# A change to a kernel

A Trainium2 kernel in Tile. Each change is traced through the code before it is run; then its result is given, and at the end why.

## The inputs

From the reference program:

~~~python
kernel_name = 'mk_flamingo_gated_d1_seqx_r4_b0d138'
~~~

The reference program's inputs, by name, type and shape:

~~~text
x: float32 [2, 512, 1024]
ctx_4096: float32 [2, 1024, 1024]
g_xattn: float32 [1]
g_ffn: float32 [1]
L0_xattn_x1_scale: float32 [1]
L0_xattn_x1_zp: float32 [1]
L0_xattn_x2_scale: float32 [1]
L0_xattn_x2_zp: float32 [1]
L0_ffn_gate_t: int32 [3584, 1024]
L0_ffn_up_t: int32 [3584, 1024]
L0_ffn_down_t: int32 [1024, 3584]
L0_ffn_gate_s: float32 [3584]
L0_ffn_up_s: float32 [3584]
L0_ffn_down_s: float32 [1024]
~~~

## The kernel

This version passes the check below.

~~~python
from contextlib import ExitStack
import concourse.bass as bass
import concourse.tile as tile
from concourse import bass_isa, mybir
from concourse.bass import ts
from concourse.masks import make_identity
from concourse._compat import with_exitstack
F32 = mybir.dt.float32
F16 = mybir.dt.float16
I16 = mybir.dt.int16
I32 = mybir.dt.int32
AF = mybir.ActivationFunctionType
ALU = mybir.AluOpType
PSUM = bass.MemoryType.PSUM
P = 128
B, S, H, FF = 2, 512, 1024, 3584
KC = H // P
KH = KC // 2
NFC = FF // P
NP = NFC // 2
NT = S // P
NH = H // 512
GROUP = 2
GROUPS = (((0, 1, 2, 3),), ((0, 1), (2, 3)))
LN1 = ("vgvg", "gvgv")
LN2 = ("vgvg", "aaaa")
BANKS = {"ps": 5, "po": 3}
UNITS = {"d2": 10, "hc": 16, "s2": 5, "t2": 12}
NPRE = 3
QMAX = 255.0
MAGIC = 12582912.0
CS = 32.0
EPS = 1e-5
XS = 256.0
@with_exitstack
def tile_flamingo_gated(
    ctx: ExitStack,
    tc: tile.TileContext,
    x: bass.AP,
    ctx_in: bass.AP,
    scal: bass.AP,
    gu_t: bass.AP,
    down_t: bass.AP,
    gu_s: bass.AP,
    down_s: bass.AP,
    out: bass.AP,
):
    nc = tc.nc
    const = ctx.enter_context(tc.tile_pool(name="const", bufs=1))
    main = ExitStack()
    blk = main.enter_context(tc.tile_pool(name="blk", bufs=B * NT))
    xp = main.enter_context(tc.tile_pool(name="xp", bufs=1))
    wp = main.enter_context(tc.tile_pool(name="wp", bufs=3))
    up_ = main.enter_context(tc.tile_pool(name="up", bufs=1))
    ps = main.enter_context(tc.tile_pool(name="ps", bufs=1, space=PSUM))
    drp = ctx.enter_context(tc.tile_pool(name="drp", bufs=1, space=bass.MemoryType.DRAM))
    x2d = drp.tile([B, S, H], F32, tag="x2d", name="x2d")
    def bank(name, shape=(P, 512), dtype=F32, tag="ps"):
        return ps.tile(list(shape), dtype, tag=tag, name=name, bufs=BANKS[tag])
    def unit(name, shape=(P, 512), dtype=F32, tag="t2"):
        return up_.tile(list(shape), dtype, tag=tag, name=name, bufs=UNITS[tag])
    sc = const.tile([P, 6], F32, tag="sc", name="sc")
    nc.sync.dma_start(out=sc, in_=scal.partition_broadcast(P))
    ep_pool = tc.tile_pool(name="ep", bufs=4)
    ep = ep_pool.__enter__()
    xt, cr = [], {}
    for b in range(B):
        for i in range(NT):
            t = blk.tile([P, H], F32, tag="blk", name=f"x{b}_{i}")
            nc.sync.dma_start(out=t, in_=x[b, ts(i, P), :])
            xt.append(t)
        for k in range(KC):
            t = ep.tile([P, H], F32, tag="cr", name=f"cr_{b}_{k}", bufs=9)
            last = nc.sync.dma_start(out=t, in_=ctx_in[b, ts(k, P), :])
            cr[b, k] = t
    ident = const.tile([P, P], F32, tag="ident", name="ident")
    make_identity(nc, ident)
    ident_h = const.tile([P, P], F16, tag="identh", name="ident_h")
    nc.vector.tensor_copy(ident_h, ident)
    ones_h = const.tile([P, P], F16, tag="onesh", name="ones_h")
    nc.vector.memset(ones_h, 1.0)
    warm = const.tile([P, 1], F32, tag="warm", name="warm")
    nc.vector.memset(warm, 1.0)
    tg = const.tile([P, 2], F32, tag="tg", name="tg")
    nc.scalar.activation(tg, sc[:, 0:2], AF.Tanh)
    nc.scalar.activation(warm, warm, AF.Sqrt)
    rs, zp, nzr, nd = [], [], [], []
    for j in range(2):
        s_j, z_j = sc[:, 2 + 2 * j : 3 + 2 * j], sc[:, 3 + 2 * j : 4 + 2 * j]
        r = const.tile([P, 1], F32, tag=f"rs{j}", name=f"rs{j}")
        nc.vector.reciprocal(r, s_j)
        zc = const.tile([P, 1], F32, tag=f"zc{j}", name=f"zc{j}")
        nc.vector.tensor_scalar(zc, z_j, 0.0, QMAX, ALU.max, ALU.min)
        mz = const.tile([P, 1], F32, tag=f"mz{j}", name=f"mz{j}")
        nc.vector.tensor_scalar(mz, zc, MAGIC, None, ALU.add)
        nz = const.tile([P, 1], F32, tag=f"nz{j}", name=f"nz{j}")
        nc.vector.tensor_scalar(nz, mz, MAGIC, -1.0, ALU.subtract, ALU.mult)
        n = const.tile([P, 1], F32, tag=f"nd{j}", name=f"nd{j}")
        nc.vector.scalar_tensor_tensor(n, nz, -1.0, z_j, ALU.mult, ALU.subtract)
        rs.append(r)
        zp.append(z_j)
        nzr.append(nz)
        nd.append(n)
    dl = const.tile([P, 2, P], F16, tag="dl", name="dl")
    nds = const.tile([P, 2], F32, tag="nds", name="nds")
    nc.vector.tensor_scalar(nds[:, 0:1], nd[0], 1.0 / CS, None, ALU.mult)
    nc.vector.tensor_scalar(dl[:, 0, :], ones_h, nds[:, 0:1], None, ALU.mult)
    nc.vector.tensor_sub(nds[:, 1:2], nds[:, 0:1], dl[:, 0, 0:1])
    nc.vector.tensor_scalar(dl[:, 1, :], ones_h, nds[:, 1:2], None, ALU.mult)
    nkd1 = const.tile([P, 1], F32, tag="nkd1", name="nkd1")
    nc.vector.tensor_scalar(nkd1, nd[0], float(H), None, ALU.mult)
    coef = const.tile([P, 1], F32, tag="coef", name="coef")
    nc.vector.tensor_mul(coef, sc[:, 2:3], sc[:, 4:5])
    nc.vector.tensor_mul(coef, coef, tg[:, 0:1])
    nd1c = const.tile([P, 1], F32, tag="nd1c", name="nd1c")
    nc.vector.tensor_mul(nd1c, nd[1], coef)
    rowc = const.tile([P, B * NT], F32, tag="rowc", name="rowc")
    X = {}
    stats = const.tile([P, 288], F32, tag="stats", name="stats")
    free = iter(range(288))
    def small(n=1):
        c = [next(free) for _ in range(n)]
        return stats[:, c[0] : c[-1] + 1]
    def rstd_of(v, scale):
        n = v.shape[1]
        r, e, a = small(n), small(n), small(n)
        nc.scalar.activation(r, v, AF.Sqrt)
        nc.vector.reciprocal(r, r)
        nc.vector.tensor_mul(e, r, r)
        nc.vector.tensor_mul(e, e, v)
        nc.vector.tensor_scalar(e, e, 0.5, 1.5, ALU.mult, ALU.subtract)
        nc.vector.scalar_tensor_tensor(a, e, -scale, r, ALU.mult, ALU.mult)
        return a
    marks = {}
    def quantize(c, src, n):
        q = c.bitcast(I16)
        nc.scalar.activation(q, src, AF.Relu, bias=zp[n], scale=rs[n])
        nc.vector.tensor_scalar(c, q, QMAX, nzr[n], ALU.min, ALU.add)
    def quant_rows(b):
        pool, tag = ((xp, "X0"), (wp, "w8"))[b]
        mv = small(2 * NT)
        for i in range(NT):
            st = small(6 * NH)
            for h in range(NH):
                nc.vector.bn_stats(st[:, ts(h, 6)], xt[b * NT + i][:, ts(h, 512)])
            nc.vector.bn_aggr(mv[:, ts(i, 2)], st)
        mv = mv.rearrange("p (i t) -> p i t", t=2)
        mean, v, nm = small(NT), small(NT), small(NT)
        nc.vector.tensor_scalar(v, mv[:, :, 1], EPS, None, ALU.add)
        nc.vector.tensor_copy(mean, mv[:, :, 0])
        a = rstd_of(v, 1.0)
        nc.vector.scalar_tensor_tensor(nm, mean, -1.0, a, ALU.mult, ALU.mult)
        for i in range(NT):
            xi, ai, ni = xt[b * NT + i], a[:, i : i + 1], nm[:, i : i + 1]
            if i % 2 == 0:
                yy = wp.tile([P, 2, H], F32, tag="w8", name=f"y_{b}{i}")
            y = yy[:, i % 2, :]
            if LN1[b][i] == "v":
                nc.vector.tensor_scalar(
                    y, xi, mean[:, i : i + 1], ai, ALU.subtract, ALU.mult
                )
            elif LN1[b][i] == "g":
                nc.gpsimd.tensor_scalar(y, xi, ai, ni, ALU.mult, ALU.add)
            else:
                nc.scalar.activation(y, xi, AF.Identity, bias=ni, scale=ai)
            c1 = unit(f"c1_{b}{i}", (P, H), F16, tag="hc")
            quantize(c1, y, 0)
            if i == 0:
                c1T = pool.tile([P, NT, KC, P], F16, tag=tag, name=f"c1T_{b}")
            t = c1T[:, i]
            if b == 0:
                tr = bank(f"tr_{b}{i}", (P, KC, P), F16)
                for k in range(KC):
                    nc.tensor.transpose(tr[:, k, :], c1[:, ts(k, P)], ident_h)
                nc.vector.tensor_copy(t, tr)
            else:
                nc.sync.dma_start(out=t, in_=c1, transpose=True)
        return [c1T[:, i] for i in range(NT)]
    def quant_ctx(b):
        c2s = []
        for k in range(KC):
            c2 = unit(f"c2_{b}{k}", (P, H), F16, tag=("d2", "t2")[b])
            quantize(c2, cr[b, k], 1)
            c2s.append(c2)
        return c2s
    def attention(b, c1T, c2s):
        sb = [bank(f"s_{b}_{h}", tag="po") for h in range(NH)]
        pa = {}
        together = range((3, 2)[b])
        def mm(i, h, k):
            if k == 0:
                pa[i, h] = bank(
                    f"pa_{b}_{i}_{h}", tag="ps" if i < 2 or (i, h) == (2, 0) else "po"
                )
            nc.tensor.matmul(
                pa[i, h], c1T[i][:, k, :], c2s[k][:, ts(h, 512)],
                start=k == 0, stop=False,
            )
        for k in range(KC):
            for h in range(NH):
                nc.tensor.matmul(
                    sb[h], ident_h, c2s[k][:, ts(h, 512)],
                    start=k == 0, stop=k == KC - 1,
                )
            for i in together:
                for h in range(NH):
                    mm(i, h, k)
        s = ep.tile([P, NH, 512], F16, tag="s", name=f"s_{b}", bufs=1)
        for h in range(NH):
            nc.scalar.activation(s[:, h, :], sb[h], AF.Copy, scale=CS)
        sums = []
        for i in range(NT):
            xi = xt[b * NT + i]
            sm = small(NH)
            for h in range(NH):
                if i not in together:
                    for k in range(KC):
                        mm(i, h, k)
                for part in range(2):
                    nc.tensor.matmul(
                        pa[i, h], dl[:, part, :], s[:, h, :],
                        start=False, stop=part == 1,
                    )
                nc.vector.scalar_tensor_tensor(
                    xi[:, ts(h, 512)], pa[i, h], coef, xi[:, ts(h, 512)],
                    ALU.mult, ALU.add, accum_out=sm[:, h : h + 1],
                )
            nc.scalar.dma_start(out=x2d[b, ts(i, P), :], in_=xi)
            sums.append(sm)
        return sums
    def row_sums(b, c1T):
        pr = bank(f"pr_{b}", (P, NT), tag="po")
        for i in range(NT):
            for k in range(KC):
                nc.tensor.matmul(
                    pr[:, i : i + 1], c1T[i][:, k, :], ones_h[:, 0:1],
                    start=k == 0, stop=k == KC - 1,
                )
        nc.vector.tensor_scalar(
            rowc[:, ts(b, NT)], pr, nkd1, nd1c, ALU.add, ALU.mult
        )
    def normalize(b, tiles, sums):
        n = len(tiles)
        nm, ss, v = small(n), small(n), small(n)
        for j, i in enumerate(tiles):
            nj = nm[:, j : j + 1]
            nc.vector.tensor_scalar(
                nj, sums[i][:, 0:1], sums[i][:, 1:2], -1.0 / H, ALU.add, ALU.mult
            )
            nc.scalar.activation(
                junk, xt[b * NT + i], AF.Square, bias=nj, accum_out=ss[:, j : j + 1]
            )
        nc.vector.tensor_scalar(v, ss, 1.0 / H, EPS, ALU.mult, ALU.add)
        a = rstd_of(v, XS)
        na = small(n)
        nc.vector.tensor_mul(na, nm, a)
        for j, i in enumerate(tiles):
            xi = xt[b * NT + i]
            aj, nj = a[:, j : j + 1], nm[:, j : j + 1]
            eng = LN2[b][i]
            if eng == "a":
                marks["norm"] = nc.scalar.activation(
                    xi, xi, AF.Identity, bias=na[:, j : j + 1], scale=aj
                )
            else:
                (nc.vector if eng == "v" else nc.gpsimd).tensor_scalar(
                    xi, xi, nj, aj, ALU.add, ALU.mult
                )
    def split(dst, src, eng=None, pool=False):
        if pool:
            nc.gpsimd.tensor_scalar(dst[:, 0, :], src, 1.0, 0.0, ALU.mult, ALU.add)
        else:
            nc.scalar.copy(dst[:, 0, :], src)
        return (eng or nc.vector).tensor_sub(dst[:, 1, :], src, dst[:, 0, :])
    gus = const.tile([P, 2, NFC], F32, tag="gus", name="gus")
    dsb = const.tile([P, H], F32, tag="dsb", name="dsb")
    junk = ep.tile([P, H], F16, tag="junk", name="junk", bufs=1)
    c1T0 = quant_rows(0)
    c2s0 = quant_ctx(0)
    c1T1 = quant_rows(1)
    c2s1 = quant_ctx(1)
    sums0 = attention(0, c1T0, c2s0)
    x0 = [xp.tile([P, 2, KH, S], F16, tag=f"X{h}", name=f"X{h}") for h in range(2)]
    X["11"] = lambda part, k: x0[0][:, part, k, :]
    X["21"] = lambda part, k: x0[1][:, part, k, :]
    for g in GROUPS[0]:
        normalize(0, g, sums0)
    for i in range(NT):
        xn = xt[i]
        for half in range(2):
            hl = unit(f"hl{half}_{i}", (P, 2, 512), F16, tag="s2")
            marks["hl", half, i] = split(
                hl, xn[:, ts(half, 512)], (nc.vector, nc.gpsimd)[half], half == 1
            )
            nc.sync.dma_start(
                out=x0[half][:, :, :, ts(i, P)].rearrange("p a k s -> p (a k) s"),
                in_=hl.rearrange("p a h -> p (a h)"), transpose=True,
            )
    row_sums(0, c1T0)
    sums1 = attention(1, c1T1, c2s1)
    row_sums(1, c1T1)
    for dst, src in ((gus, gu_s), (dsb, down_s.partition_broadcast(P))):
        with tc.issue_after(last.ins):
            nc.sync.dma_start(out=dst, in_=src)
    m = const.tile([P, NFC], F32, tag="m", name="m")
    nc.vector.tensor_mul(m, gus[:, 0, :], gus[:, 1, :])
    mm = const.tile([P, 1], F32, tag="mm", name="mm")
    nc.vector.tensor_reduce(
        mm, m, mybir.AxisListType.X, ALU.max, apply_absolute_value=True
    )
    ma = const.tile([P, 1], F32, tag="ma", name="ma")
    nc.gpsimd.partition_all_reduce(ma, mm, P, bass_isa.ReduceOp.max)
    nc.vector.tensor_scalar(ma, ma, 1e-30, 256.0, ALU.max, ALU.mult)
    mp = const.tile([P, 1], I32, tag="mp", name="mp")
    nc.vector.tensor_scalar(
        mp, ma.bitcast(I32), 0x7F800000, None, ALU.bitwise_and
    )
    ihs = mp.bitcast(F32)
    hs = const.tile([P, 1], F32, tag="hs", name="hs")
    nc.vector.reciprocal(hs, ihs)
    nc.vector.tensor_scalar(gus[:, 0, :], gus[:, 0, :], 1.0 / XS, None, ALU.mult)
    nc.vector.tensor_scalar(gus[:, 1, :], gus[:, 1, :], hs, 1.0 / XS, ALU.mult, ALU.mult)
    nc.vector.tensor_scalar(dsb, dsb, tg[:, 1:2], ihs, ALU.mult, ALU.mult)
    W, SW, D, HC, HF, early = {}, {}, {}, {}, {}, {}
    seen_bits = const.tile([P, 512], I32, tag="bits", name="seen_bits")
    nc.vector.memset(seen_bits, 0)
    def load(p):
        w = wp.tile([P, 2, KC, 2 * P], F16, tag="w8", name=f"w_{p}")
        nc.gpsimd.dma_start(out=w, in_=gu_t[p])
        W[p] = w
    def load_down(p):
        D[p] = [unit(f"d_{p}_{t}", (P, 2, 512), F16, tag="d2") for t in range(2)]
        for t in range(2):
            nc.gpsimd.dma_start(
                out=D[p][t].rearrange("p a h -> p (a h)"), in_=down_t[p, :, t, :]
            )
    def combine(p):
        w = W[p]
        lo, hi = slice(0, KH), slice(KH, KC)
        a11, a12 = w[:, :, lo, :P], w[:, :, hi, :P]
        a21, a22 = w[:, :, lo, P:], w[:, :, hi, P:]
        s = [unit(f"s_{p}_{n}", (P, 2, KH, P), F16, tag="s2") for n in range(4)]
        nc.vector.tensor_add(s[0], a21, a22)
        nc.vector.tensor_sub(s[1], s[0], a11)
        nc.vector.tensor_sub(s[2], a11, a21)
        nc.vector.tensor_sub(s[3], a12, s[1])
        SW[p] = s
    def look_up(p):
        look([W[p][:, j, ts(h, KH), :] for j in range(2) for h in range(2)])
    def combine_down(p):
        d0, d1 = D[p][:2]
        e = [unit(f"e_{p}_{n}", (P, 2, 512), F16, tag="d2") for n in range(2)]
        nc.vector.tensor_sub(e[0][:, 0], d0[:, 1], d0[:, 0])
        nc.vector.tensor_sub(e[0][:, 1], d1[:, 1], e[0][:, 0])
        nc.vector.tensor_sub(e[1][:, 0], d1[:, 1], d0[:, 1])
        nc.vector.tensor_sub(e[1][:, 1], d1[:, 0], e[0][:, 1])
        D[p] += e
        look([d0, d1])
    def look(tiles):
        for t in tiles:
            t = t.bitcast(I32)
            o = seen_bits
            if len(t.shape) == 3:
                o = o.rearrange("p (a b) -> p a b", a=t.shape[1])
            nc.vector.tensor_tensor(o, o, t, ALU.bitwise_or)
    def product(pp, wsel, n, first):
        for k in range(KH):
            for part in range(2):
                nc.tensor.matmul(
                    pp, wsel(k), X[n](part, k),
                    start=first and k == 0 and part == 0,
                    stop=k == KH - 1 and part == 1,
                    skip_group_check=not first,
                )
    def w_of(p, j, half, t):
        return lambda k: W[p][:, j, half * KH + k, ts(t, P)]
    def s_of(p, n, j):
        return lambda k: SW[p][n][:, j, k, :]
    def finish(p, t, b, gate, up):
        c = 2 * p + t
        sg = unit(f"h_{c}_{b}")
        nc.scalar.activation(sg, gate, AF.Silu, scale=gus[:, 0, c : c + 1])
        nc.vector.scalar_tensor_tensor(
            sg, up, gus[:, 1, c : c + 1], sg, ALU.mult, ALU.mult
        )
        HF[p, b, t] = sg
        return sg
    def parts(p, n, src, eng=None):
        HC[p, n] = unit(f"hc{n}_{p}", (P, 2, 512), F16, tag="hc")
        split(HC[p, n], src, eng)
    def ffn_first(p):
        a, c11 = [], []
        pre = "po" if p < NPRE else "ps"
        pp = [bank(f"P_{p}_{j}", tag=pre) for j in range(2)]
        for j in range(2):
            product(pp[j], w_of(p, j, 0, 0), "11", True)
            t = unit(f"a_{p}_{j}", tag="hc" if p < NPRE else "t2")
            nc.scalar.copy(t, pp[j])
            a.append(t)
        for j in range(2):
            q = bank(f"Q_{p}_{j}", tag=pre)
            product(q, w_of(p, j, 1, 0), "21", True)
            t = unit(f"c11_{p}_{j}")
            nc.vector.tensor_add(t, q, a[j])
            c11.append(t)
        early[p] = (a, pp, c11)
        if p >= NPRE:
            first_hidden(p)
    def first_hidden(p):
        parts(p, "11", finish(p, 0, 0, *early[p][2]))
    def ffn_rest(p):
        a, pp, _ = early[p]
        apart = p < NPRE
        if apart:
            with tc.issue_after(marks["norm"].ins):
                first_hidden(p)
            pp = [bank(f"P2_{p}_{j}") for j in range(2)]
        u2, u3, rr, c22, c12 = [], [], [], [], []
        def snap(src, j, nm):
            t = unit(f"{nm}_{p}_{j}")
            if apart:
                nc.vector.tensor_add(t, src, a[j])
            else:
                nc.scalar.copy(t, src)
            return t
        for j in range(2):
            product(pp[j], s_of(p, 1, j), "t2", apart)
            u2.append(snap(pp[j], j, "u2"))
        for j in range(2):
            r = bank(f"R_{p}_{j}")
            product(r, s_of(p, 0, j), "t1", True)
            rr.append(r)
        for j in range(2):
            product(pp[j], s_of(p, 2, j), "t3", False)
            u3 = snap(pp[j], j, "u3")
            t = unit(f"c22_{p}_{j}")
            nc.vector.tensor_add(t, rr[j], u3)
            c22.append(t)
        h11 = finish(p, 1, 1, *c22)
        parts(p, "22", h11)
        for j in range(2):
            product(rr[j], s_of(p, 3, j), "22", False)
            t = unit(f"c12_{p}_{j}")
            nc.vector.tensor_add(t, rr[j], u2[j])
            c12.append(t)
        h10 = finish(p, 0, 1, *c12)
        h00 = HF[p, 0, 0]
        s1 = unit(f"s1_{p}")
        nc.vector.tensor_add(s1, h10, h11)
        s2 = unit(f"s2_{p}")
        nc.vector.tensor_sub(s2, s1, h00)
        parts(p, "s2", s2)
        parts(p, "s1", s1)
        s3 = unit(f"s3_{p}")
        nc.gpsimd.tensor_sub(s3, h00, h10)
        parts(p, "s3", s3)
        c21 = []
        for j in range(2):
            product(pp[j], w_of(p, j, 1, 1), "t4", False)
            c21.append(snap(pp[j], j, "c21") if apart else pp[j])
        h01 = finish(p, 1, 0, *c21)
        parts(p, "12", h01)
        s4 = unit(f"s4_{p}")
        nc.vector.tensor_sub(s4, h01, s2)
        parts(p, "s4", s4)
    acc = [None] * (B * NT)
    def down(pairs, first, last):
        if first:
            for b in range(B):
                for i in range(NT):
                    acc[b * NT + i] = blk.tile([P, H], F32, tag="blk", name=f"acc{b}_{i}")
        def mm(pp, hn, t, h, i, start):
            for p in pairs:
                for part in range(2):
                    nc.tensor.matmul(
                        pp, HC[p, hn][:, part, :][:, ts(i, P)], D[p][t][:, h, :],
                        start=start and p == pairs[0] and part == 0,
                        stop=p == pairs[-1] and part == 1,
                        skip_group_check=not start,
                    )
        seen = set()
        def add(pp, b, h, i):
            a = acc[b * NT + i][:, ts(h, 512)]
            if first and (b, h, i) not in seen:
                nc.scalar.copy(a, pp)
            else:
                nc.vector.tensor_add(a, pp, a)
            seen.add((b, h, i))
        if not last:
            for i in range(NT):
                pp = bank(f"dp_{pairs[0]}_{i}", tag="po")
                mm(pp, "11", 0, 0, i, True)
                add(pp, 0, 0, i)
                q = bank(f"dq_{pairs[0]}_{i}", tag="po")
                mm(q, "12", 1, 0, i, True)
                add(q, 0, 0, i)
                mm(pp, "s2", 2, 1, i, False)
                add(pp, 0, 1, i)
                r = bank(f"dr_{pairs[0]}_{i}", tag="po")
                mm(r, "s1", 2, 0, i, True)
                add(r, 1, 1, i)
                mm(pp, "s3", 3, 0, i, False)
                add(pp, 1, 1, i)
                mm(r, "s4", 1, 1, i, False)
                add(r, 0, 1, i)
                mm(pp, "22", 3, 1, i, False)
                add(pp, 1, 0, i)
            return
        for i in range(NT):
            for b in range(B):
                n = b * NT + i
                for h in range(NH):
                    x2 = unit(f"xr_{n}_{h}", tag="s2")
                    nc.sync.dma_start(out=x2, in_=x2d[b, ts(i, P), ts(h, 512)])
                    ah = acc[n][:, ts(h, 512)]
                    nc.gpsimd.tensor_mul(ah, ah, dsb[:, ts(h, 512)])
                    nc.vector.scalar_tensor_tensor(
                        ah, x2, rowc[:, n : n + 1], ah, ALU.add, ALU.add
                    )
        def copy(pp, i, n):
            t = unit(f"o{n}_{i}")
            nc.scalar.copy(t, pp)
            return t
        def put_out(pp, b, h, i, t=None):
            if t is None:
                t = unit(f"o_{b}_{h}_{i}")
                nc.vector.tensor_mul(t, pp, dsb[:, ts(h, 512)])
            else:
                nc.vector.tensor_add(t, pp, t)
                nc.vector.tensor_mul(t, t, dsb[:, ts(h, 512)])
            eng = nc.vector if i == NT - 1 else nc.gpsimd
            eng.tensor_add(t, t, acc[b * NT + i][:, ts(h, 512)])
            nc.sync.dma_start(out=out[b, ts(i, P), ts(h, 512)], in_=t)
        two = (0, 1)
        pp = {i: bank(f"dp_l_{i}", tag="po") for i in two}
        r = {i: bank(f"dr_l_{i}") for i in two}
        a, u2, u3 = {}, {}, {}
        for i in two:
            mm(pp[i], "11", 0, 0, i, True)
            a[i] = copy(pp[i], i, "a")
        for i in two:
            mm(r[i], "s1", 2, 0, i, True)
        for i in two:
            mm(pp[i], "s2", 2, 1, i, False)
            u2[i] = copy(pp[i], i, "u2")
        for i in two:
            mm(pp[i], "s3", 3, 0, i, False)
            u3[i] = copy(pp[i], i, "u3")
            put_out(r[i], 1, 1, i, u3[i])
        for i in two:
            q = bank(f"dq_l_{i}")
            mm(q, "12", 1, 0, i, True)
            put_out(q, 0, 0, i, a[i])
        for i in two:
            mm(r[i], "s4", 1, 1, i, False)
            put_out(r[i], 0, 1, i, u2[i])
        for i in two:
            mm(pp[i], "22", 3, 1, i, False)
            put_out(pp[i], 1, 0, i)
        for i in range(2, NT):
            pp = bank(f"dp_l_{i}", tag="po")
            mm(pp, "11", 0, 0, i, True)
            a = copy(pp, i, "a")
            q = bank(f"dq_l_{i}")
            mm(q, "12", 1, 0, i, True)
            put_out(q, 0, 0, i, a)
            mm(pp, "s2", 2, 1, i, False)
            u2 = copy(pp, i, "u2")
            r = bank(f"dr_l_{i}")
            mm(r, "s1", 2, 0, i, True)
            mm(pp, "s3", 3, 0, i, False)
            u3 = copy(pp, i, "u3")
            put_out(r, 1, 1, i, u3)
            mm(r, "s4", 1, 1, i, False)
            put_out(r, 0, 1, i, u2)
            mm(pp, "22", 3, 1, i, False)
            put_out(pp, 1, 0, i)
    ep_pool.__exit__(None, None, None)
    xl = main.enter_context(tc.tile_pool(name="xl", bufs=1, reuse_waits="tile"))
    xc = {}
    for n in ("t2", "t1", "t3", "t4", "22"):
        xc[n] = xl.tile([P, 2, KH, S], F16, tag=f"X{n}", name=f"X{n}")
        X[n] = lambda part, k, t=xc[n]: t[:, part, k, :]
    for g in GROUPS[1]:
        normalize(1, g, sums1)
    zs, ys = xt[:NT], xt[NT:]
    def put(n, i, src, eng=None):
        hl = unit(f"hl{n}_{i}", (P, 2, 512), F16)
        split(hl, src, eng)
        nc.sync.dma_start(
            out=xc[n][:, :, :, ts(i, P)].rearrange("p a k s -> p (a k) s"),
            in_=hl.rearrange("p a h -> p (a h)"), transpose=True,
        )
    tt = {}
    def difference(n, i, a, b, eng):
        tt[n, i] = unit(f"{n}_{i}", tag="d2")
        marks[n] = eng.tensor_sub(tt[n, i], a, b)
    lo, hi = slice(0, 512), slice(512, H)
    for i in range(NT):
        difference("t1", i, ys[i][:, lo], zs[i][:, lo], nc.vector)
        difference("t2", i, ys[i][:, hi], tt["t1", i], nc.vector)
        put("t2", i, tt["t2", i])
    for i in range(NT):
        put("t1", i, tt["t1", i])
    for p, mk in zip(range(NPRE), (marks["hl", 1, i] for i in (0, 1, 3))):
        with tc.issue_after(mk.ins):
            load(p)
        ffn_first(p)
    for i in range(NT):
        difference("t3", i, ys[i][:, hi], ys[i][:, lo], nc.gpsimd)
        put("t3", i, tt["t3", i], nc.gpsimd)
    for i in range(NT):
        put("22", i, ys[i][:, hi], nc.gpsimd)
    for i in range(NT):
        difference("t4", i, zs[i][:, hi], tt["t2", i], nc.vector)
        put("t4", i, tt["t4", i])
    groups = [list(range(p, min(p + GROUP, NP))) for p in range(0, NP, GROUP)]
    for p in range(NP):
        if p >= NPRE:
            load(p)
        combine(p)
        if p >= NPRE:
            look_up(p)
            ffn_first(p)
        else:
            with tc.issue_after(marks["t4"].ins):
                look_up(p)
        if p % GROUP == 0 and p > 0:
            down(groups[p // GROUP - 1], p == GROUP, False)
        load_down(p)
        ffn_rest(p)
        combine_down(p)
    nc.vector.tensor_scalar(seen_bits, seen_bits, 0x40004000, None, ALU.bitwise_and)
    wide = const.tile([P, 1], I32, tag="wide", name="wide")
    nc.vector.tensor_reduce(wide, seen_bits, mybir.AxisListType.X, ALU.max)
    wide_f = const.tile([P, 1], F32, tag="widef", name="wide_f")
    nc.vector.tensor_copy(wide_f, wide)
    wide_a = const.tile([P, 1], F32, tag="widea", name="wide_a")
    nc.gpsimd.partition_all_reduce(wide_a, wide_f, P, bass_isa.ReduceOp.max)
    nc.vector.tensor_scalar(wide, wide_a, 1.0, None, ALU.min)
    down(groups[-1], len(groups) == 1, True)
    main.close()
    flag = nc.values_load(
        wide[0:1, 0:1], min_val=0, max_val=1,
        skip_runtime_bounds_check_because="it is 0 or 1",
    )
    with tc.If(flag != 0):
        ffn_of_any_integers(
            tc, x2d, rowc, gu_t, down_t, gus, dsb, ident, out
        )
def ffn_of_any_integers(tc, x2d, rowc, gu_t, down_t, gus, dsb, ident, out):
    nc = tc.nc
    GQ = 7
    with ExitStack() as ctx:
        xs = ctx.enter_context(tc.tile_pool(name="fx", bufs=1))
        sm = ctx.enter_context(tc.tile_pool(name="fsm", bufs=2))
        wf = ctx.enter_context(tc.tile_pool(name="fw", bufs=2))
        hp = ctx.enter_context(tc.tile_pool(name="fh", bufs=GQ + 1))
        dp = ctx.enter_context(tc.tile_pool(name="fd", bufs=GQ))
        ep = ctx.enter_context(tc.tile_pool(name="fe", bufs=2))
        ps = ctx.enter_context(tc.tile_pool(name="fps", bufs=2, space=PSUM))
        xnT = [
            xs.tile([P, KC, S], F32, tag=f"xnT{b}", name=f"xnT{b}") for b in range(B)
        ]
        xt = []
        for n in range(B * NT):
            b, i = n // NT, n % NT
            t = xs.tile([P, H], F32, tag=f"x{n}", name=f"fx{n}")
            nc.sync.dma_start(out=t, in_=x2d[b, ts(i, P), :])
            nc.vector.tensor_scalar(t, t, rowc[:, n : n + 1], None, ALU.add)
            xt.append(t)
            st = sm.tile([P, NH, 6], F32, tag="st", name=f"fst{n}")
            for h in range(NH):
                nc.vector.bn_stats(st[:, h, :], t[:, ts(h, 512)])
            mv = sm.tile([P, 2], F32, tag="mv", name=f"fmv{n}")
            nc.vector.bn_aggr(mv, st.rearrange("p a b -> p (a b)"))
            v = sm.tile([P, 1], F32, tag="v", name=f"fv{n}")
            nc.vector.tensor_scalar(v, mv[:, 1:2], EPS, None, ALU.add)
            r = sm.tile([P, 1], F32, tag="r", name=f"fr{n}")
            nc.scalar.activation(r, v, AF.Sqrt)
            nc.vector.reciprocal(r, r)
            e = sm.tile([P, 1], F32, tag="e", name=f"fe{n}")
            nc.vector.tensor_scalar(e, r, r, v, ALU.mult, ALU.mult)
            nc.vector.tensor_scalar(e, e, 0.5, 1.5, ALU.mult, ALU.subtract)
            nc.vector.tensor_scalar(e, e, r, -XS, ALU.mult, ALU.mult)
            y = ep.tile([P, H], F32, tag="y", name=f"fy{n}")
            nc.vector.tensor_scalar(y, t, mv[:, 0:1], e, ALU.subtract, ALU.mult)
            for g in range(KC // 4):
                tr = ps.tile([P, 4, P], F32, tag="a", name=f"ftr{n}_{g}")
                for k in range(4):
                    nc.tensor.transpose(tr[:, k, :], y[:, ts(4 * g + k, P)], ident)
                nc.scalar.copy(xnT[b][:, 4 * g : 4 * g + 4, ts(i, P)], tr)
        for q in range(0, NFC, GQ):
            hs, ds = [], []
            for c in range(q, q + GQ):
                p, t = c // 2, c % 2
                w = wf.tile([P, 2, KC, P], F32, tag="w", name=f"fw{c}")
                for j in range(2):
                    nc.gpsimd.dma_start(out=w[:, j], in_=gu_t[p][:, j, :, ts(t, P)])
                d = dp.tile([P, H], F32, tag="d", name=f"fd{c}")
                nc.gpsimd.dma_start(out=d, in_=down_t[p, :, t, :])
                h = hp.tile([P, B * S], F32, tag="h", name=f"fh{c}")
                for b in range(B):
                    pp = [
                        ps.tile([P, S], F32, tag="ab"[j], name=f"fp{c}_{b}_{j}")
                        for j in range(2)
                    ]
                    for j in range(2):
                        for k in range(KC):
                            nc.tensor.matmul(
                                pp[j], w[:, j, k, :], xnT[b][:, k, :],
                                start=k == 0, stop=k == KC - 1,
                            )
                    sg = ep.tile([P, S], F32, tag="sg", name=f"fsg{c}_{b}")
                    nc.scalar.activation(
                        sg, pp[0], AF.Silu, scale=gus[:, 0, c : c + 1]
                    )
                    nc.vector.scalar_tensor_tensor(
                        h[:, ts(b, S)], pp[1], gus[:, 1, c : c + 1], sg,
                        ALU.mult, ALU.mult,
                    )
                hs.append(h)
                ds.append(d)
            for n in range(B * NT):
                for hh in range(NH):
                    po = ps.tile([P, 512], F32, tag="c", name=f"fo{q}_{n}_{hh}")
                    for m in range(GQ):
                        nc.tensor.matmul(
                            po, hs[m][:, ts(n, P)], ds[m][:, ts(hh, 512)],
                            start=m == 0, stop=m == GQ - 1,
                        )
                    o = ep.tile([P, 512], F32, tag="o", name=f"fot{q}_{n}_{hh}")
                    nc.vector.tensor_mul(o, po, dsb[:, ts(hh, 512)])
                    x_ = xt[n][:, ts(hh, 512)]
                    nc.vector.tensor_add(x_, x_, o)
                if q == NFC - GQ:
                    nc.sync.dma_start(out=out[n // NT, ts(n % NT, P), :], in_=xt[n])
def kernel(**inputs):
    import numpy as np
    import concourse.bacc as bacc
    from concourse.bass_utils import run_bass_kernel_spmd
    a = {k: np.asarray(v) for k, v in inputs.items()}
    def by_hidden(w):
        return w.reshape(NP, 2 * P, KC, P).transpose(0, 3, 2, 1)
    arrays = {
        "x_dram": np.ascontiguousarray(a["x"]),
        "ctx_dram": np.ascontiguousarray(a["ctx_4096"]),
        "scal_dram": np.concatenate(
            [
                a[n].reshape(1)
                for n in (
                    "g_xattn", "g_ffn",
                    "L0_xattn_x1_scale", "L0_xattn_x1_zp",
                    "L0_xattn_x2_scale", "L0_xattn_x2_zp",
                )
            ]
        ),
        "gu_dram": np.ascontiguousarray(
            np.stack(
                [by_hidden(a["L0_ffn_gate_t"]), by_hidden(a["L0_ffn_up_t"])], axis=2
            )
        ),
        "down_dram": np.ascontiguousarray(
            a["L0_ffn_down_t"].T.reshape(NP, 2, P, H).transpose(0, 2, 1, 3)
        ),
        "gus_dram": np.ascontiguousarray(
            np.stack(
                [
                    a["L0_ffn_gate_s"].reshape(NFC, P).T,
                    a["L0_ffn_up_s"].reshape(NFC, P).T,
                ],
                axis=1,
            )
        ),
        "ds_dram": np.ascontiguousarray(a["L0_ffn_down_s"]),
    }
    nc = bacc.Bacc("TRN2", target_bir_lowering=False, num_devices=1)
    args = [
        nc.dram_tensor(n, v.shape, mybir.dt.from_np(v.dtype), kind="ExternalInput").ap()
        for n, v in arrays.items()
    ]
    out = nc.dram_tensor("out_dram", (B, S, H), F32, kind="ExternalOutput").ap()
    with tile.TileContext(nc, schedule_with_timeline_sim=True) as tc:
        tile_flamingo_gated(tc, *args, out)
    r = run_bass_kernel_spmd(nc, [arrays], core_ids=[0])
    return r.results[0]["out_dram"]
~~~

## The check

Each version is built for the chip and then run in the instruction-level simulator with its race detector on. The run must end, and the outputs must be finite and agree with the reference within bounds. A version can fail by a data race, a semaphore race, a deadlock, NaN or inf, wrong values, a read of memory that it has not written, or a refusal by the build. The simulator fills memory that was never written with NaN and refuses most reads of bytes that still belong to an earlier tile. Tile gives a tile its slot at its first write; tiles of one tag take their slots in the order in which the code first writes them, while other ready work may be reordered; a deadlock over slots is found when the kernel is built.

## Change 1, to the kernel above

~~~diff
--- before.py
+++ after.py
@@ -82,8 +82,9 @@
     warm = const.tile([P, 1], F32, tag="warm", name="warm")
     nc.vector.memset(warm, 1.0)
     tg = const.tile([P, 2], F32, tag="tg", name="tg")
-    nc.scalar.activation(tg, sc[:, 0:2], AF.Tanh)
-    nc.scalar.activation(warm, warm, AF.Sqrt)
+    ins = nc.scalar.activation(tg, sc[:, 0:2], AF.Tanh)
+    with tc.issue_after(ins.ins):
+        nc.scalar.activation(warm, warm, AF.Sqrt)
     rs, zp, nzr, nd = [], [], [], []
     for j in range(2):
         s_j, z_j = sc[:, 2 + 2 * j : 3 + 2 * j], sc[:, 3 + 2 * j : 4 + 2 * j]
@@ -394,7 +395,7 @@
         pp = [bank(f"P_{p}_{j}", tag=pre) for j in range(2)]
         for j in range(2):
             product(pp[j], w_of(p, j, 0, 0), "11", True)
-            t = unit(f"a_{p}_{j}", tag="hc" if p < NPRE else "t2")
+            t = unit(f"a_{p}_{j}", tag="d2" if p < NPRE else "t2")
             nc.scalar.copy(t, pp[j])
             a.append(t)
         for j in range(2):
@@ -585,7 +586,7 @@
         normalize(1, g, sums1)
     zs, ys = xt[:NT], xt[NT:]
     def put(n, i, src, eng=None):
-        hl = unit(f"hl{n}_{i}", (P, 2, 512), F16)
+        hl = unit(f"hl{n}_{i}", (P, 2, 512), F16, tag="hc")
         split(hl, src, eng)
         nc.sync.dma_start(
             out=xc[n][:, :, :, ts(i, P)].rearrange("p a k s -> p (a k) s"),
~~~

### Trace

1. Hunks in order.
   - Hunk one binds the Tanh activation to `ins` and traces the `warm` Sqrt inside `tc.issue_after(ins.ins)`. It touches `tg`, `warm` and the ScalarE order.
   - Hunk two moves `a_{p}_{j}` for p < NPRE = 3 from tag `hc` (16 slots) to tag `d2` (10 slots), which is six tiles.
   - Hunk three moves the `hl` tiles of `put` from the default tag `t2` (12 slots) to `hc` (16 slots), which is 5 names × 4 = 20 tiles.

2. Hunk one. Does the new edge close a cycle? Tanh reads `sc`, written by the first DMA, and Sqrt reads `warm`, written by a memset. Both sit on ScalarE, and the edge runs from earlier code to later code. Tanh depends on nothing that Sqrt produces, so no cycle arises. The name `ins` is not used elsewhere in the function body.

3. Sizes. `a` is (P, 512) F32 = 2048 bytes per partition. The `d2` tiles are (P, 2, 512) F16 = 2048, (P, H) F16 = 2048 or (P, 512) F32 = 2048. `hl` is 2048 and `hc` tiles are 2048. Slot sizes do not grow, and the `UNITS` counts are unchanged, so space is the same.

4. Hunk three, tag `hc`. The first-write order is now c1 ×8, then hl for t2, t1, t3, 22 and t4 (20 tiles), then the `parts` tiles, seven per p. Each c1 is freed by its transposes (PE for b = 0, DMA for b = 1). Each hl is freed by its own transposing DMA into `xc[n]`, which needs no later `hc` tile. The `parts` tiles of p = 0 are first written in `ffn_rest(0)`, the first of them through `first_hidden(0)`, and come after all hl. A group then holds 14 of 16. At p = 2, `down(groups[0], ...)` is written before `ffn_rest(2)`, so those 14 are released by earlier code. This tag makes progress.

5. Hunk two, tag `d2`. First writes in code order:
   - c2_00 to c2_07 (8 tiles);
   - t1_0, t2_0, ..., t1_3, t2_3 (8 tiles);
   - a_0_0, a_0_1, a_1_0, a_1_1, a_2_0, a_2_1 (6 tiles, from `ffn_first(p)` in the loop over `range(NPRE)`);
   - t3_0 to t3_3, then t4_0 to t4_3, then d_0_0 and the rest.

6. Releases. The c2 tiles of b = 0 end with `attention(0, ...)`. Each t1_i is read by `difference("t2", i, ys[i][:, hi], tt["t1", i], ...)` and by `put("t1", i, tt["t1", i])`, both written before the `ffn_first` loop, so it is freed. Each t2_i is read by `put("t2", ...)` and again by `difference("t4", i, zs[i][:, hi], tt["t2", i], nc.vector)`, so it lives until t4_i has been written.

7. How long does `a` live? `early[p] = (a, pp, c11)` hands it to `ffn_rest(p)`, where `apart` is true for p = 0, 1, 2. There `snap` does `nc.vector.tensor_add(t, src, a[j])` for u2, u3 and lastly c21. The c21 call follows `product(pp[j], w_of(p, j, 1, 1), "t4", False)`. That product reads `X["t4"]`, filled by `put("t4", i, tt["t4", i])`. So all six `a` tiles live until t4_0 to t4_3 exist.

8. Count by hand after a_2_1 is written, with every c2 and t1 freed: t2_0 to t2_3 hold 4 slots and the six `a` tiles hold 6, so 10 of 10 are taken. The next tile of the tag is t3_0. It needs a slot from either a t2_i, freed only by t4_i, or an `a`, freed only after t4 is complete. t4_0 is itself a `d2` tile queued behind t3_0 to t3_3.

9. Can reordering escape? Tiles of the tag are first written in code order, so t3_0 cannot take a slot ahead of the `a` tiles. Even if t4_0 were tried first, its own write needs a free slot before t2_0 is released, and none is free. The PE and DVE work that could still run needs t3 or t4 data before it frees anything in `d2`. Before the change, the four t2 tiles with the t3 tiles passing through left at least two free slots; the six `a` tiles sat in `hc`.

10. Weighing. Hunks one and three close. Hunk two leaves a circular wait over slots: t3_0 waits on `a` or t2, and both wait on t4_i, which waits on a `d2` slot. It holds on every schedule and is found when the kernel is built, before any value, race or NaN could appear. The forecast is a deadlock.

Verdict before the run: it deadlocks (chance of passing: 3 in 100).

### Result

The version deadlocked.

~~~text
DeadlockException: Deadlock detected!
Tile w_3_1689 (needed by I-1690, InstDMACopy from kernel.py::330) is waiting for a slot of tag 'w8' of pool 'wp' (bufs=3); all of that tag's slots are held by w_0_820, w_1_866, w_2_912.
Tile t3_0_958 (needed by I-959, InstTensorTensor from kernel.py::598) is waiting for a slot of tag 'd2' of pool 'up' (bufs=10); all of that tag's slots are held by a_0_0_832, a_0_1_842, a_1_0_878, a_1_1_888, a_2_0_924, a_2_1_934, t2_0_774, t2_1_782, t2_2_790, t2_3_798.
Tile s_1_3_1194 (needed by I-1198, InstTensorTensor from kernel.py::347) is waiting for a slot of tag 's2' of pool 'up' (bufs=5); all of that tag's slots are held by s_0_2_1024, s_0_3_1025, s_1_0_1191, s_1_1_1192, s_1_2_1193.
Tile P2_1_1_1214 (needed by I-1225, InstMatmult from kernel.py::370) is waiting for a slot of tag 'ps' of pool 'ps' (bufs=5); all of that tag's slots are held by P2_0_0_1044, P2_0_1_1045, P2_1_0_1213, R_0_0_1066, R_0_1_1075.
If the tiles on a line above must be live at the same time, raise bufs= for their tag or give some of them another tag.
  line 784, in kernel: with tile.TileContext(nc, schedule_with_timeline_sim=True) as tc:
~~~

## Why change 1 failed

Another version passed the same check. Against the failing version:

~~~diff
--- before.py
+++ after.py
@@ -592,29 +592,26 @@
             out=xc[n][:, :, :, ts(i, P)].rearrange("p a k s -> p (a k) s"),
             in_=hl.rearrange("p a h -> p (a h)"), transpose=True,
         )
-    tt = {}
-    def difference(n, i, a, b, eng):
-        tt[n, i] = unit(f"{n}_{i}", tag="d2")
-        marks[n] = eng.tensor_sub(tt[n, i], a, b)
     lo, hi = slice(0, 512), slice(512, H)
+    t2 = [unit(f"t2_{i}", tag="d2") for i in range(NT)]
     for i in range(NT):
-        difference("t1", i, ys[i][:, lo], zs[i][:, lo], nc.vector)
-        difference("t2", i, ys[i][:, hi], tt["t1", i], nc.vector)
-        put("t2", i, tt["t2", i])
+        nc.vector.tensor_sub(zs[i][:, lo], ys[i][:, lo], zs[i][:, lo])
+        nc.vector.tensor_sub(t2[i], ys[i][:, hi], zs[i][:, lo])
+        put("t2", i, t2[i])
     for i in range(NT):
-        put("t1", i, tt["t1", i])
+        put("t1", i, zs[i][:, lo])
     for p, mk in zip(range(NPRE), (marks["hl", 1, i] for i in (0, 1, 3))):
         with tc.issue_after(mk.ins):
             load(p)
         ffn_first(p)
     for i in range(NT):
-        difference("t3", i, ys[i][:, hi], ys[i][:, lo], nc.gpsimd)
-        put("t3", i, tt["t3", i], nc.gpsimd)
+        nc.gpsimd.tensor_sub(ys[i][:, lo], ys[i][:, hi], ys[i][:, lo])
+        put("t3", i, ys[i][:, lo], nc.gpsimd)
     for i in range(NT):
         put("22", i, ys[i][:, hi], nc.gpsimd)
     for i in range(NT):
-        difference("t4", i, zs[i][:, hi], tt["t2", i], nc.vector)
-        put("t4", i, tt["t4", i])
+        marks["t4"] = nc.vector.tensor_sub(zs[i][:, hi], zs[i][:, hi], t2[i])
+        put("t4", i, zs[i][:, hi])
     groups = [list(range(p, min(p + GROUP, NP))) for p in range(0, NP, GROUP)]
     for p in range(NP):
         if p >= NPRE:
~~~

The `d2` tag has 10 slots. `t = unit(f"a_{p}_{j}", tag="d2" if p < NPRE else "t2")` puts six `a` tiles there, and they are first written before `t3_0`.

Each `a` is last read by `snap(pp[j], j, "c21")`, after the product over `X["t4"]`. Each `t2_i` is last read by `difference("t4", i, zs[i][:, hi], tt["t2", i], nc.vector)`. The message lists exactly these holders: six `a` and four `t2`, 10 of 10.

`t3_0` therefore waits on tiles that need `t4`, while the `t4` tiles stand behind `t3` in the same tag. The deciding rules are the stated first-write order and the lifetimes in the code.

The `w8`, `s2` and `ps` lines are likely consequences: the `R_0` and `P2_0` banks wait for `X["t3"]` or later products, and `w_0` for the `t4` product.

The passing version writes t1 into `zs[i][:, lo]`, t3 into `ys[i][:, lo]` and t4 into `zs[i][:, hi]`. After the eight `c2` tiles of b = 0 are freed, `d2` then takes only 4 + 6 = 10 tiles before the first `t4` subtraction, and that subtraction needs no new slot and releases `t2_0`. This removes the cycle rather than silencing the check. In the first kernel the `a` tiles sat in `hc`, leaving 6 `d2` slots beside the four `t2`.

On a chip. The build stops while the instructions are being ordered, so no program exists and nothing reaches a chip.

The trace in hindsight. Steps 7 and 8 decided it: the `a` lifetime reaches past `t4`, and 4 + 6 fills all 10 slots, as the message's holder list confirms. Recounted: seven `parts` tiles per p, 14 per group, 20 `hl` tiles and six `a` tiles all hold. "left at least two free slots" in step 9 stands even with four `t3` tiles live at once, until `t4_0` is written. The doubts about the Tanh edge and about `hl` in `hc`, closed in steps 2 and 4, are settled for the check, since the passing version keeps both hunks. No step rested on left-out lines.

To carry over. When a tile moves to another tag, list the tiles of that tag still live at each later first write, and check whether any holder's last reader depends on a tile of the same tag that is first written later.
